# A change to a kernel

A Trainium2 kernel in raw Bass. Each change is traced through the code before it is run; then its result is given, and at the end why.

## The inputs

The reference program's inputs, by name, type and shape:

~~~text
x: float32 [32, 32, 256]
ctx_512: float32 [32, 257, 128]
L0_xattn_Wq: float32 [256, 256]
L0_xattn_bq: float32 [256]
L0_xattn_Wk: float32 [128, 256]
L0_xattn_bk: float32 [256]
L0_xattn_Wv: float32 [128, 256]
L0_xattn_bv: float32 [256]
L0_xattn_Wo: float32 [256, 256]
L0_xattn_bo: float32 [256]
L0_attn_gain: float32 []
L0_attn_w_q: float32 [256, 256]
L0_attn_w_k: float32 [256, 256]
L0_attn_w_v: float32 [256, 256]
L0_attn_w_o: float32 [256, 256]
L0_ffn_gate_w: float32 [8, 256]
L0_ffn_beta: float32 [8]
L0_ffn_gate_proj_w: float32 [8, 256, 512]
L0_ffn_up_proj_w: float32 [8, 256, 512]
L0_ffn_down_proj_w: float32 [8, 512, 256]
L0_ffn_shared_gate_w: float32 [1, 256, 512]
L0_ffn_shared_up_w: float32 [1, 256, 512]
L0_ffn_shared_down_w: float32 [1, 512, 256]
~~~

## The kernel

This version passes the check below. Parts that the changes do not touch are left out, as marked.

~~~python
import concourse.bass as bass
from concourse import mybir
from contextlib import ExitStack
F32 = mybir.dt.float32
F32R = mybir.dt.float32r
F16 = mybir.dt.float16
I32 = mybir.dt.int32
U32 = mybir.dt.uint32
ALU = mybir.AluOpType
ACT = mybir.ActivationFunctionType
AX = mybir.AxisListType
B, S, E = 32, 32, 256
LK, C = 257, 128
H, D = 16, 16
NE, M = 8, 512
P = 128
TOK = B * S
NT = TOK // P
SPT = P // S
G = 4
CB = 8
NCH = B // CB
CT = CB * S
LKP = LK + 1
TILES = (2 * TOK + NE * (P - 1)) // P
LN_EPS = 1e-5
MP_EPS = 1e-4
MP_MIX = 0.5 / (0.5 ** 2 + 0.5 ** 2) ** 0.5
ATT_SHIFT = -20.0
VW = S + 1
def perceiver_kernel(nc, a, out, xs_dram, ys_dram):
    ctx = ExitStack()
    with ctx:
        def sb(name, shape, dt=F32, stack=ctx):
            return stack.enter_context(nc.sbuf_tensor(name, shape, dt))
        def sem(name):
            return ctx.enter_context(nc.semaphore(name))
        bank = [ctx.enter_context(nc.psum_tensor(f"bank{i}", [P, 512], F32)) for i in range(8)]
        ident = sb("ident", [P, P])
        ident16 = sb("ident16", [P, P], F16)
        head_mask = sb("head_mask", [P, 8, 16])
        quad_mask = sb("quad_mask", [P, 4])
        tri = sb("tri", [P, P])
        ones = sb("ones", [P, P])
        iota_i = sb("iota_i", [P, 32], I32)
        iota_f = sb("iota_f", [P, 32])
        eps_ln = sb("eps_ln", [P, 1])
        shift_c = sb("shift_c", [P, 1])
        x = sb("x", [P, NT, E])
        xn = sb("xn", [P, NT, E])
        xnT = sb("xnT", [P, 2, TOK])
        acc = sb("acc", [P, NT, E])
        ln_st = sb("ln_st", [P, NT, 6])
        ln_mv = sb("ln_mv", [P, NT, 2])
        ln_rs = sb("ln_rs", [P, NT])
        wq = sb("wq", [P, 2, E])
# ... lines 57 to 116 left out
        bd = [sb(f"bd{i}", [P, 4, P], F32, sbk) for i in range(2)]
        rden = [sb(f"rden{i}", [P, 4], F32, sbk) for i in range(2)]
        oT = sb("oT", [P, 2, TOK], F32, sbk)
        sbk.close()
        sc = ExitStack()
        wdn = sb("wdn", [P, NE, 4, E], F32, sc)
        xrow = [sb(f"xrow{i}", [P, E], F32, sc) for i in range(2)]
        xT = [sb(f"xT{i}", [P, 2, P], F32, sc) for i in range(2)]
        sg = [sb(f"sg{i}", [P, M], F32, sc) for i in range(2)]
        hid = [sb(f"hid{i}", [P, M], F32, sc) for i in range(2)]
        hT = [sb(f"hT{i}", [P, 4, P], F32, sc) for i in range(2)]
        yrow = [sb(f"yrow{i}", [P, E], F32, sc) for i in range(2)]
        yg = [sb(f"yg{i}", [P, 2, E], F32, sc) for i in range(2)]
        lg = sb("lg", [P, NT, NE], F32, sc)
        sel = sb("sel", [P, NT, NE], F32, sc)
        top = sb("top", [P, NT, 8], F32, sc)
        tidx = sb("tidx", [P, NT, 8], U32, sc)
        tix = sb("tix", [P, 2, NT], F32, sc)
        oh = sb("oh", [P, 2, NT, NE], F32, sc)
        both = sb("both", [P, NT, NE], F32, sc)
        tmp = sb("tmp", [P, 2, NT, NE], F32, sc)
        gate = sb("gate", [P, 2, NT], F32, sc)
        before = sb("before", [P, NE, NT + 1], F32, sc)
# ... lines 140 to 144 left out
        tend = sb("tend", [P, NE + 1], F32, sc)
        cmpj = sb("cmpj", [P, 24, NE], F32, sc)
        te_f = sb("te_f", [P, 24], F32, sc)
        te_i = sb("te_i", [P, 24], I32, sc)
        sl_f = sb("sl_f", [P, 2, NT], F32, sc)
        sl_i = sb("sl_i", [P, 2, NT], I32, sc)
        sb("spacer", [P, 128], F32, sc)
        wgu = sb("wgu", [P, NE, 2, 2, M], F32, sc)
        sgu = sb("sgu", [P, 2, 2, M], F32, sc)
        sdn = sb("sdn", [P, 4, E], F32, sc)
        sc.close()
        def s_(names):
            return [sem(n) for n in names.split()]
        ld_x, ld_w, ld_m, ld_b, ld_s, ld_e, ld_d, zero_row, xs_zero = s_("ld_x ld_w ld_m ld_b ld_s ld_e ld_d zero_row xs_zero")
        ld_c = s_("ld_c0 ld_c1")
        pool_k, pool_c, dve_c, act_c = s_("pool_k pool_c dve_c act_c")
        ln_stat, ln_dev, ln_rows, ln_tr, ln_outA, ln_outV = s_("ln_stat ln_dev ln_rows ln_tr ln_outA ln_outV")
        res_bias = sem("res_bias")
        wkt_ps, wkt_ok, cl_ok, gwt_ok = s_("wkt_ps wkt_ok cl_ok gwt_ok")
        w4_sq, w4_rt, w4_n, w4_ps, w4_ok = s_("w4_sq w4_rt w4_n w4_ps w4_ok")
        Q_ps, q_out, q_his, q_los = s_("Q_ps q_out q_his q_los")
        QP_ps, qp_his, qp_los = s_("QP_ps qp_his qp_los")
        C_ps, c_his, c_los = s_("C_ps c_his c_los")
        V_ps, v_his, v_los = s_("V_ps v_his v_los")
        S_ps, mx, mxb, nmx, KB_ps, kb_out, exps, p_his, p_los, p_last = s_("S_ps mx mxb nmx KB_ps kb_out exps p_his p_los p_last")
        T_ps, t_out, U_ps, u_out = s_("T_ps t_out U_ps u_out")
        VL_ps, vl_out, heads_ok, CC_ps, cc_out, WO_ps, x2_ok = s_("VL_ps vl_out heads_ok CC_ps cc_out WO_ps x2_ok")
        QK_ps, qk_out, sq_ok, ss_ok, rt_ok, VT_ps, vt_out = s_("QK_ps qk_out sq_ok ss_ok rt_ok VT_ps vt_out")
        qkn_ok, qbA, qbP, SB_ps, exb, bd_ok, OB_ps, o_out, W2_ps, x3_ok = s_("qkn_ok qbA qbP SB_ps exb bd_ok OB_ps o_out W2_ps x3_ok")
        LG_ps, both_ok, RK_ps, gl_ok, ge_ok, te_ok, slot_ok, scat = s_("LG_ps both_ok RK_ps gl_ok ge_ok te_ok slot_ok scat")
        row_in, y_st, g_in = s_("row_in0 row_in1"), s_("y_st0 y_st1"), s_("g_in0 g_in1")
        XT_ps, xt_out, G_ps, GU_ps, silu_ok, hid_ok, HT_ps, ht_out, Y_ps, y_out = s_("XT_ps xt_out G_ps GU_ps silu_ok hid_ok HT_ps ht_out Y_ps y_out")
        o_ok, stored = s_("o_ok stored")
        N_SMALL, N_BIAS = 7, 4
        x_rows = a["x"].rearrange("b s e -> (b s) e").rearrange("(t p) e -> p t e", p=P)
        out_rows = out.rearrange("b s e -> (b s) e").rearrange("(t p) e -> p t e", p=P)
        c_rows = a["ctx_512"][:, 0:256, :].rearrange("b (t p) c -> p b t c", p=P)
        ps_s = bank[0:4]
        ps_t = bank[4:6]
        ps_x = bank[6]
        ps_u = bank[7]
        def wait(eng, s, v):
            if not isinstance(v, int) or v > 0:
                eng.wait_ge(s, v)
        def heads(v):
            return v.rearrange("p (h d) -> p h d", d=D)
        with nc.Block() as block:
            @block.sync
            def _(sp):
                sp.dma_start(x[:, 0:4, :], x_rows[:, 0:4, :]).then_inc(ld_x, 16)
                sp.dma_start(x[:, 4:8, :], x_rows[:, 4:8, :]).then_inc(ld_x, 16)
                sp.dma_start(wk[:, :], a["L0_xattn_Wk"]).then_inc(ld_w, 16)
                sp.dma_start(wq[:, :, :], a["L0_xattn_Wq"].rearrange("(k p) n -> p k n", p=P)).then_inc(ld_w, 16)
                sp.dma_start(wv[:, :], a["L0_xattn_Wv"]).then_inc(ld_w, 16)
                for dst, name in ((bq, "bq"), (bk, "bk")):
                    sp.dma_start(dst[:, :], a["L0_xattn_" + name].rearrange("(k p) -> p k", p=P), allow_slow_non_contiguous=True).then_inc(ld_w, 16)
                def context(c, h):
                    b0 = c * CB + 4 * h
                    for t in range(2):
                        sp.dma_start(cin[h][:, :, t, :], c_rows[:, bass.ds(b0, 4), t, :]).then_inc(ld_c[h], 16)
                    sp.dma_start(crow[h][:, :, :], a["ctx_512"][bass.ds(b0, 4), 256:257, :].rearrange("b a c -> a b c")).then_inc(ld_c[h], 16)
                context(0, 0)
                context(0, 1)
                sp.dma_start(last_all[:, :], a["ctx_512"][:, 256, :]).then_inc(ld_m, 16)
                sp.dma_start(gw[:, :], a["L0_ffn_gate_w"]).then_inc(ld_m, 16)
                for n, w in enumerate(("w_q", "w_k", "w_v", "w_o")):
                    sp.dma_start(wraw[:, n, :, :], a["L0_attn_" + w].rearrange("(o p) n -> p o n", p=P)).then_inc(ld_m, 16)
                sp.dma_start(wo[:, :, :], a["L0_xattn_Wo"].rearrange("(k p) n -> p k n", p=P)).then_inc(ld_m, 16)
                with sp.Fori(0, NCH - 1) as i:
                    for h in range(2):
                        sp.wait_ge(C_ps, i * CB + 4 * (h + 1))
                        context(i + 1, h)
                sp.wait_ge(WO_ps, NT)
                sp.dma_start(sgu[:, 0, :, :], a["L0_ffn_shared_gate_w"].rearrange("a (k p) m -> p (a k) m", p=P)).then_inc(ld_s, 16)
                sp.dma_start(sgu[:, 1, :, :], a["L0_ffn_shared_up_w"].rearrange("a (k p) m -> p (a k) m", p=P)).then_inc(ld_s, 16)
                sp.dma_start(sdn[:, :, :], a["L0_ffn_shared_down_w"].rearrange("a (k p) n -> p (a k) n", p=P)).then_inc(ld_s, 16)
                for e in range(NE):
                    sp.dma_start(wgu[:, e, 0, :, :], a["L0_ffn_gate_proj_w"][e].rearrange("(k p) m -> p k m", p=P)).then_inc(ld_e, 16)
                    sp.dma_start(wgu[:, e, 1, :, :], a["L0_ffn_up_proj_w"][e].rearrange("(k p) m -> p k m", p=P)).then_inc(ld_e, 16)
                sp.wait_ge(W2_ps, NT)
                for e in range(NE):
                    sp.dma_start(wdn[:, e, :, :], a["L0_ffn_down_proj_w"][e].rearrange("(k p) n -> p k n", p=P)).then_inc(ld_d, 16)
                def rows_in(n, s):
                    sp.dma_start(xrow[s][:, :], xs_dram[bass.ds(n * P, P), :]).then_inc(row_in[s], 16)
                def rows_out(n, s):
                    sp.wait_ge(y_out, n + 1 + NT)
                    sp.dma_start(ys_dram[bass.ds(n * P, P), :], yrow[s][:, :]).then_inc(y_st[s], 16)
                sp.wait_ge(scat, 16 * 2 * NT)
                rows_in(0, 0)
                rows_in(1, 1)
                for k in range(TILES):
                    if k + 2 < TILES:
                        sp.wait_ge(XT_ps, k + 1)
                        rows_in(k + 2, k % 2)
                    rows_out(k, k % 2)
                for t in range(NT):
                    sp.wait_ge(o_ok, t + 1)
                    sp.dma_start(out_rows[:, t, :], acc[:, t, :]).then_inc(stored, 16)
                sp.wait_ge(stored, 16 * NT)
            @block.gpsimd
            def _(pool):
                n = [0]
                def link(ins):
                    n[0] += 1
                    ins.then_inc(pool_c, 1)
                    pool.wait_ge(pool_c, n[0])
                for ap, v in ((ones, 1.0), (ident, 0.0), (tri, 1.0), (quad_mask, 1.0), (eps_ln, LN_EPS), (shift_c, ATT_SHIFT)):
                    link(pool.memset(ap[:, :], v))
                link(pool.memset(head_mask[:, :, :], 1.0))
# ... lines 254 to 261 left out
                link(pool.affine_select(out=quad_mask[:, :], in_=quad_mask[:, :], compare_op=ALU.is_ge, fill=0.0,
                                        base=S - 1, pattern=[[S, 4]], channel_multiplier=-1))
                link(pool.affine_select(out=tri[:, :], in_=tri[:, :], compare_op=ALU.is_ge, fill=0.0,
                                        base=-1, pattern=[[1, P]], channel_multiplier=-1))
                pool.iota(iota_i[:, :], pattern=[[1, 32]], base=0, channel_multiplier=0).then_inc(pool_k, 1)
                pool.dma_start(bv[:, :], a["L0_xattn_bv"].partition_broadcast(P)).then_inc(ld_b, 16)
                pool.dma_start(bo[:, :], a["L0_xattn_bo"].partition_broadcast(P)).then_inc(ld_b, 16)
                pool.dma_start(beta[:, :], a["L0_ffn_beta"].partition_broadcast(P)).then_inc(ld_b, 16)
                pool.dma_start(gain[:, :], a["L0_attn_gain"].partition_broadcast(P)).then_inc(ld_b, 16)
                pool.memset(acc[:, 0, :], 0.0).then_inc(zero_row, 1)
                pool.wait_ge(zero_row, 1)
                for j in range(TILES):
                    pool.dma_start(xs_dram[j * P:(j + 1) * P, :], acc[:, 0, :]).then_inc(xs_zero, 16)
                pool.wait_ge(ln_rows, NT)
                pool.wait_ge(ld_b, 16 * N_BIAS)
                for t in range(NT):
                    pool.tensor_tensor(out=x[:, t, :], in0=x[:, t, :], in1=bo[:, :], op=ALU.add).then_inc(res_bias, 1)
                def split(c, j):
                    g = c * CB + j
                    pool.wait_ge(exps, g * G + G)
                    wait(pool, T_ps, (g - 1) * 2)
                    pool.tensor_copy(stats[:, bass.ds(g, 1), 1, :],
                                     prob[j % 4][:, :, 256:257].rearrange("p g a -> p a g")).then_inc(p_last, 1)
                    pool.tensor_scalar(out=p_hi[j % 2][:, :, :], in0=prob[j % 4][:, :, 0:256], scalar1=1.0, scalar2=0.0,
                                       op0=ALU.mult, op1=ALU.add).then_inc(p_his, 1)
                    pool.wait_ge(p_his, g + 1)
                    pool.tensor_tensor(out=p_lo[j % 2][:, :, :], in0=prob[j % 4][:, :, 0:256], in1=p_hi[j % 2][:, :, :],
                                       op=ALU.subtract).then_inc(p_los, 1)
# ... lines 290 to 298 left out
                for t in range(NT):
                    pool.wait_ge(qkn_ok, t + 1)
                    wait(pool, SB_ps, 2 * (t - 1))
                    for b in (2, 3):
                        last = pool.tensor_scalar(out=qb[t % 2][:, :, b, :], in0=qn[t % 2][:, :].rearrange("p (h n) -> p h n", h=2),
                                                  scalar1=quad_mask[:, b:b + 1], scalar2=1.0, op0=ALU.mult, op1=ALU.mult)
                    last.then_inc(qbP, 1)
                pool.wait_ge(slot_ok, 1)
                pool.wait_ge(xs_zero, 16 * TILES)
                for t in range(NT):
                    for r in range(2):
                        pool.indirect_dma_start(xs_dram, bass.IndirectOffsetOnAxis(ap=sl_i[:, r, t:t + 1], axis=0),
                                                xn[:, t, :], None).then_inc(scat, 16)
                pool.wait_ge(y_st[0], 16 * (TILES // 2 + 1))
                pool.wait_ge(y_st[1], 16 * (TILES // 2))
                for t in range(NT):
                    wait(pool, o_ok, t - 1)
                    for r in range(2):
                        pool.indirect_dma_start(yg[t % 2][:, r, :], None, ys_dram,
                                                bass.IndirectOffsetOnAxis(ap=sl_i[:, r, t:t + 1], axis=0)).then_inc(g_in[t % 2], 16)
            @block.scalar
            def _(act):
                def copy(o, i):
                    return act.activation(o, i, ACT.Copy)
                def layer_norm(k, banks):
                    act.wait_ge(ln_stat, k + 1)
                    act.activation(ln_rs[:, :], ln_mv[:, :, 1], ACT.Sqrt, bias=eps_ln[:, 0:1]).then_inc(ln_dev, 1)
                    for h in range(2):
                        act.wait_ge(ln_tr, 4 * k + 2 * h + 1)
                        copy(xnT[:, 0, h * 512:(h + 1) * 512], banks[2 * h][:, :]).then_inc(ln_outA, 1)
                act.wait_ge(pool_k, 1)
                layer_norm(0, bank)
                act.wait_ge(w4_sq, 1)
# ... lines 332 to 338 left out
                def q_hi_(c):
                    act.wait_ge(q_out, 2 * c + 2)
                    copy(q_hi[:, :, :], q_f[:, :, :]).then_inc(q_his, 1)
                def c_hi_(c, j):
                    g = c * CB + j
                    act.wait_ge(C_ps, g + 1)
                    wait(act, S_ps, 2 * (g - 3))
                    copy(cT_hi[j % 4][:, 0:LK], ps_x[:, 0:LK]).then_inc(c_his, 1)
                def v_hi_(c, j):
                    g = c * CB + j
                    act.wait_ge(V_ps, g + 1)
                    copy(v_hi[j][:, :, :], ps_x[:, :].rearrange("p (t n) -> p t n", t=2)).then_inc(v_his, 1)
                def qp_view(t, p):
                    g, h0 = p // 2, 2 * (p % 2)
                    return t[:, :, g, h0:h0 + 2, :].rearrange("f b h q -> f h b q")
                def qp_hi_(c, p):
                    act.wait_ge(QP_ps, c * CB + p + 1)
                    if p == 0:
                        wait(act, S_ps, 2 * CB * c)
                    copy(qp_view(qp_hi, p), ps_s[p % 4][:, :].rearrange("f (h b q) -> f h b q", h=2, b=CB)).then_inc(qp_his, 1)
                def exp_(c, j, half):
                    n = c * CB + j
                    act.wait_ge(nmx, 2 * n + half + 1)
                    if half == 0:
                        wait(act, p_los, n - 3)
                        wait(act, p_last, n - 3)
                    for g in (2 * half, 2 * half + 1):
                        act.activation(prob[j % 4][:, g, :], ps_s[g][:, 0:LK], ACT.Exp, bias=negmax[j % 4][:, g:g + 1],
                                       accum_out=stats[:, bass.ds(n, 1), 0, g:g + 1]).then_inc(exps, 1)
                def step(c, j, ahead):
                    if j + 2 < CB:
                        exp_(c, j + 2, 0)
                    if j + 3 < CB:
                        c_hi_(c, j + 3)
                    if j + 2 < CB:
                        exp_(c, j + 2, 1)
                    if j + 3 < CB:
                        v_hi_(c, j + 3)
# ... lines 377 to 435 left out
                act.wait_ge(gl_ok, 1)
                act.activation(gate[:, :, :], gate[:, :, :], ACT.Exp, scale=-1.0).then_inc(ge_ok, 1)
                def silu(q):
                    s = q % 2
                    act.wait_ge(G_ps, q + 1)
                    wait(act, hid_ok, q - 1)
                    act.activation(sg[s][:, :], bank[2 * s][:, :], ACT.Silu).then_inc(silu_ok, 1)
                def hidden(q):
                    act.wait_ge(HT_ps, q + 1)
                    wait(act, Y_ps, q - 1)
                    copy(hT[q % 2][:, :, :], bank[5][:, :].rearrange("p (k n) -> p k n", k=4)).then_inc(ht_out, 1)
# ... lines 447 to 457 left out
            def _(dve):
                n = [0]
                def link(ins):
                    n[0] += 1
                    ins.then_inc(dve_c, 1)
                    dve.wait_ge(dve_c, n[0])
                def tt(o, i0, i1, op):
                    return dve.tensor_tensor(out=o, in0=i0, in1=i1, op=op)
                def layer_norm(k, banks, ready):
# ... lines 467 to 475 left out
                    for t in range(NT):
                        dve.tensor_scalar(out=xn[:, t, :], in0=x[:, t, :], scalar1=ln_mv[:, t, 0:1], scalar2=ln_rs[:, t:t + 1],
                                          op0=ALU.subtract, op1=ALU.mult).then_inc(ln_rows, 1)
                    for h in range(2):
                        dve.wait_ge(ln_tr, 4 * k + 2 * h + 2)
                        dve.tensor_copy(xnT[:, 1, h * 512:(h + 1) * 512], banks[2 * h + 1][:, :]).then_inc(ln_outV, 1)
                def x_in(t):
                    if t == 0:
                        dve.wait_ge(ld_x, 32)
                layer_norm(0, bank, x_in)
                dve.wait_ge(pool_k, 1)
                dve.tensor_copy(iota_f[:, :], iota_i[:, :]).then_inc(dve_c, 1)
                link(dve.tensor_copy(ident16[:, :], ident[:, :]))
# ... lines 489 to 493 left out
                link(last)
                dve.wait_ge(ld_w, 80)
                link(dve.tensor_copy(wv_hi[:, :], wv[:, :]))
                link(tt(wv_lo[:, :], wv[:, :], wv_hi[:, :].bitcast(F32), ALU.subtract))
# ... lines 498 to 508 left out
                def q_out_(c):
# ... lines 510 to 513 left out
                    for h in range(2):
                        dve.tensor_scalar(out=q_f[:, h, :], in0=ps_u[:, h * CT:(h + 1) * CT], scalar1=bq[:, h:h + 1],
                                          scalar2=float(D) ** -0.5, op0=ALU.add, op1=ALU.mult).then_inc(q_out, 1)
                    dve.wait_ge(q_his, c + 1)
                    tt(q_lo[:, :, :], q_f[:, :, :], q_hi[:, :, :].bitcast(F32), ALU.subtract).then_inc(q_los, 1)
                def c_lo_(c, j):
                    dve.wait_ge(c_his, c * CB + j + 1)
                    tt(cT_lo[j % 4][:, 0:LK], ps_x[:, 0:LK], cT_hi[j % 4][:, 0:LK].bitcast(F32), ALU.subtract).then_inc(c_los, 1)
                def v_lo_(c, j):
                    dve.wait_ge(v_his, c * CB + j + 1)
                    tt(v_lo[j][:, :, :], ps_x[:, :].rearrange("p (t n) -> p t n", t=2), v_hi[j][:, :, :], ALU.subtract).then_inc(v_los, 1)
                def qp_view(t, p):
                    g, h0 = p // 2, 2 * (p % 2)
                    return t[:, :, g, h0:h0 + 2, :].rearrange("f b h q -> f h b q")
                def qp_lo_(c, p):
                    dve.wait_ge(qp_his, c * CB + p + 1)
                    for h in range(2):
                        last = tt(qp_view(qp_lo, p)[:, h, :, :], ps_s[p % 4][:, h * CT:(h + 1) * CT].rearrange("f (b q) -> f b q", b=CB),
                                  qp_view(qp_hi, p)[:, h, :, :].bitcast(F32), ALU.subtract)
                    last.then_inc(qp_los, 1)
# ... lines 534 to 556 left out
                def t_out_(c, j, kt):
                    g = c * CB + j
                    dve.wait_ge(T_ps, 2 * g + kt + 1)
                    wait(dve, U_ps, g - 1)
                    dve.tensor_copy(pT[j % 2][:, kt, :, :].rearrange("p s n -> p (s n)").bitcast(U32),
                                    ps_t[kt][:, :].bitcast(U32)).then_inc(t_out, 1)
# ... lines 563 to 571 left out
                def step(c, j):
                    if j + 2 < CB:
                        max_(c, j + 2, 0)
                    t_out_(c, j, 0)
                    if j + 2 < CB:
                        max_(c, j + 2, 1)
                    t_out_(c, j, 1)
                    if j + 3 < CB:
                        c_lo_(c, j + 3)
                    u_out_(c, j)
                    if j + 3 < CB:
                        v_lo_(c, j + 3)
                def prelude(c, tail):
# ... lines 585 to 606 left out
                    if tail:
                        step(c - 1, CB - 1)
                    step(c, 0)
                    step(c, 1)
                dve.wait_ge(ld_m, 16 * N_SMALL)
                dve.wait_ge(ld_b, 16 * N_BIAS)
                dve.wait_ge(xs_zero, 16 * TILES)
                for w in range(4):
                    tt(wsq[:, 2 * w:2 * w + 2, :], wraw[:, w, :, :], wraw[:, w, :, :], ALU.mult).then_inc(dve_c, 1)
                n[0] += 4
                dve.wait_ge(dve_c, n[0])
                dve.tensor_reduce(wss[:, :, :], wsq.rearrange("p (w o) n -> p w o n", o=2), axis=AX.X, op=ALU.add).then_inc(w4_sq, 1)
                dve.wait_ge(w4_rt, 1)
                link(dve.tensor_scalar(out=wsc[:, :, :], in0=wsc[:, :, :], scalar1=E ** -0.5, scalar2=MP_EPS, op0=ALU.mult, op1=ALU.add))
                link(dve.reciprocal(wsc[:, :, :], wsc[:, :, :]))
                link(dve.tensor_scalar(out=wsc[:, :, :], in0=wsc[:, :, :], scalar1=gain[:, 0:1], scalar2=E ** -0.5, op0=ALU.mult, op1=ALU.mult))
                for w in range(4):
                    for o in range(2):
                        dve.tensor_scalar(out=wraw[:, w, o, :], in0=wraw[:, w, o, :], scalar1=wsc[:, w, o:o + 1], scalar2=None,
                                          op0=ALU.mult).then_inc(w4_n, 1)
                dve.wait_ge(wkt_ps, 2)
                dve.tensor_copy(gwT[:, :, :], bank[5][:, 0:16].rearrange("p (k e) -> p k e", k=2)).then_inc(gwt_ok, 1)
                link(dve.tensor_copy(clT[:, :], bank[5][:, 32:64]))
                dve.tensor_copy(clb[:, :, :], clT[:, :].rearrange("p (b a) -> p b a", a=1).to_broadcast([P, B, S])).then_inc(cl_ok, 1)
                prelude(0, False)
                with dve.Fori(0, NCH - 1) as i:
# ... lines 633 to 648 left out
                for t in range(NT):
                    dve.wait_ge(VL_ps, t + 1)
                    tt(heads(vl[t % 2][:, :]), heads(bank[t % 4][:, 0:E]),
                       sp_tok[:, 1, t, :].rearrange("p (h a) -> p h a", a=1).to_broadcast([P, H, D]), ALU.mult).then_inc(vl_out, 1)
                    dve.wait_ge(vl_out, t + 1)
                    link(tt(acc[:, t, :], acc[:, t, :], vl[t % 2][:, :], ALU.add))
                    link(tt(heads(acc[:, t, :]), heads(acc[:, t, :]),
                            rsum[:, t, :].rearrange("p (h a) -> p h a", a=1).to_broadcast([P, H, D]), ALU.mult))
                    tt(acc[:, t, :], acc[:, t, :], bv[:, :], ALU.add).then_inc(heads_ok, 1)
                dve.wait_ge(res_bias, NT)
                def x2_(t):
                    dve.wait_ge(WO_ps, t + 1)
                    tt(x[:, t, :], x[:, t, :], bank[t % 4][:, 0:E], ALU.add).then_inc(x2_ok, 1)
                    dve.wait_ge(x2_ok, t + 1)
                layer_norm(1, bank, x2_)
                link(dve.memset(vT[:, :, :, S:VW], 1.0))
                link(dve.memset(vT[:, :, B:B + 2, 0:S], 0.0))
                for t in range(NT):
                    dve.wait_ge(sq_ok, t + 1)
                    dve.tensor_reduce(ss[:, t, :], sq[t % 2][:, :].rearrange("p (h d) -> p h d", d=D), axis=AX.X, op=ALU.add).then_inc(ss_ok, 1)
                dve.wait_ge(rt_ok, 1)
                link(dve.tensor_scalar(out=rn[:, :, :], in0=rn[:, :, :], scalar1=D ** -0.5, scalar2=MP_EPS, op0=ALU.mult, op1=ALU.add))
# ... lines 671 to 680 left out
                def mask_(u):
                    dve.wait_ge(exb, u + 1)
                    wait(dve, OB_ps, u - 1)
                    tt(bd[u % 2][:, :, :], ex[u % 2][:, :, :],
                       head_mask[:, :, :].rearrange("p n (a k) -> p a (n k)", a=1).to_broadcast([P, 4, P]), ALU.mult).then_inc(bd_ok, 1)
                def o_(u):
                    t, h = u // 2, u % 2
                    dve.wait_ge(OB_ps, u + 1)
                    blk = bank[4 + u % 4][:, 0:4 * 3 * VW].rearrange("p (b n) -> p b n", b=4)
                    link(dve.reciprocal(rden[u % 2][:, :], blk[:, :, S]))
                    tt(oT[:, h, t * P:(t + 1) * P].rearrange("p (b s) -> p b s", b=4), blk[:, :, 0:S],
                       rden[u % 2][:, :].rearrange("p (b a) -> p b a", a=1).to_broadcast([P, 4, S]), ALU.mult).then_inc(o_out, 1)
                norm_(0)
                norm_(1)
# ... lines 695 to 705 left out
                def x3_(t):
                    dve.wait_ge(W2_ps, t + 1)
                    link(tt(xn[:, t, :], xn[:, t, :], bank[t % 4][:, 0:E], ALU.add))
                    dve.scalar_tensor_tensor(out=x[:, t, :], in0=xn[:, t, :], scalar=MP_MIX, in1=x[:, t, :], op0=ALU.mult,
                                             op1=ALU.add).then_inc(x3_ok, 1)
                    dve.wait_ge(x3_ok, t + 1)
                layer_norm(2, bank, x3_)
# ... lines 713 to 725 left out
                link(last)
                tt(both[:, :, :], oh[:, 0, :, :], oh[:, 1, :, :], ALU.add).then_inc(both_ok, 1)
                for r in range(2):
                    last = tt(tmp[:, r, :, :], oh[:, r, :, :], lg[:, :, :], ALU.mult)
                link(last)
                dve.tensor_reduce(gate[:, :, :], tmp[:, :, :, :], axis=AX.X, op=ALU.add).then_inc(gl_ok, 1)
                link(dve.memset(cz[:, :, 0:1], 0.0))
                link(dve.memset(cm[:, :, :], 1.0))
# ... lines 734 to 744 left out
                link(dve.tensor_scalar(out=sel[:, 1, :], in0=tend[:, 0:NE], scalar1=float(P), scalar2=None, op0=ALU.mult))
                link(tt(slot[:, :, :], before[:, :, 0:NT].rearrange("p e t -> p t e"), sel[:, 1:2, :].to_broadcast([P, NT, NE]), ALU.add))
                link(tt(slot[:, :, :], slot[:, :, :], bank[4][:, 128:192].rearrange("p (t e) -> p t e", t=NT), ALU.add))
                for r in range(2):
                    last = tt(tmp[:, r, :, :], oh[:, r, :, :], slot[:, :, :], ALU.mult)
                link(last)
                link(dve.tensor_reduce(sl_f[:, :, :], tmp[:, :, :, :], axis=AX.X, op=ALU.add))
                dve.tensor_copy(sl_i[:, :, :], sl_f[:, :, :]).then_inc(slot_ok, 1)
                link(tt(cmpj[:, :, :], iota_f[:, 0:24].rearrange("p (j a) -> p j a", a=1).to_broadcast([P, 24, NE]),
                        tend[:, 1:NE + 1].rearrange("p (a e) -> p a e", a=1).to_broadcast([P, 24, NE]), ALU.is_ge))
                link(dve.tensor_reduce(te_f[:, :], cmpj[:, :, :], axis=AX.X, op=ALU.add))
                dve.tensor_scalar(out=te_i[:, :], in0=te_f[:, :], scalar1=float(NE - 1), scalar2=None, op0=ALU.min).then_inc(te_ok, 1)
                dve.wait_ge(ge_ok, 1)
                link(dve.tensor_scalar(out=gate[:, :, :], in0=gate[:, :, :], scalar1=1.0, scalar2=None, op0=ALU.add))
                link(dve.reciprocal(gate[:, :, :], gate[:, :, :]))
                def up(q):
                    s = q % 2
                    dve.wait_ge(silu_ok, q + 1)
                    dve.wait_ge(GU_ps, q + 1)
                    wait(dve, HT_ps, q - 1)
                    tt(hid[s][:, :], sg[s][:, :], bank[2 * s + 1][:, :], ALU.mult).then_inc(hid_ok, 1)
                def xt_(k):
                    dve.wait_ge(XT_ps, k + 1)
                    dve.tensor_copy(xT[k % 2][:, :, :], bank[4][:, 0:256].rearrange("p (k n) -> p k n", k=2)).then_inc(xt_out, 1)
                def y_(q):
                    s = q % 2
                    dve.wait_ge(Y_ps, q + 1)
                    if q < NT:
                        tt(acc[:, q, :], x[:, q, :], bank[6 + s][:, 0:E], ALU.add).then_inc(y_out, 1)
                    else:
                        wait(dve, y_st[s], (q - NT) // 2 * 16)
                        dve.tensor_copy(yrow[s][:, :], bank[6 + s][:, 0:E]).then_inc(y_out, 1)
                up(0)
                for q in range(NT - 1):
                    up(q + 1)
                    y_(q)
                y_(NT - 1)
                xt_(0)
                xt_(1)
                up(NT)
                for k in range(TILES):
                    if k + 2 < TILES:
                        xt_(k + 2)
                    if k + 1 < TILES:
                        up(NT + k + 1)
                    y_(NT + k)
                for t in range(NT):
                    dve.wait_ge(g_in[t % 2], 32 * (t // 2 + 1))
                    link(dve.scalar_tensor_tensor(out=acc[:, t, :], in0=yg[t % 2][:, 0, :], scalar=gate[:, 0, t:t + 1], in1=acc[:, t, :],
                                                  op0=ALU.mult, op1=ALU.add))
                    dve.scalar_tensor_tensor(out=acc[:, t, :], in0=yg[t % 2][:, 1, :], scalar=gate[:, 1, t:t + 1], in1=acc[:, t, :],
                                             op0=ALU.mult, op1=ALU.add).then_inc(o_ok, 1)
            @block.tensor
            def _(pe):
                def mm(o, l, r, first=True, last=True):
                    return pe.matmul(o, l, r, start=first, stop=last)
                def layer_norm(k, banks):
                    for h in range(2):
                        pe.wait_ge(ln_rows, NT * k + 4 * h + 4)
                        for f in range(2):
                            for t in range(4):
                                last = pe.transpose(banks[2 * h + f][:, t * P:(t + 1) * P], xn[:, 4 * h + t, f * P:(f + 1) * P], ident[:, :])
                            last.then_inc(ln_tr, 1)
                pe.wait_ge(pool_k, 1)
                pe.wait_ge(ld_w, 80)
                for k in range(2):
                    last = pe.transpose(bank[4][:, k * P:(k + 1) * P], wk[:, k * P:(k + 1) * P], ident[:, :])
                last.then_inc(wkt_ps, 1)
                layer_norm(0, bank)
                pe.wait_ge(ld_m, 16 * N_SMALL)
                for k in range(2):
                    pe.transpose(bank[5][:, 8 * k:8 * k + 8], gw[:, k * P:(k + 1) * P], ident[0:NE, 0:NE])
                pe.transpose(bank[5][:, 32:64], last_all[:, :], ident[0:B, 0:B]).then_inc(wkt_ps, 1)
                pe.wait_ge(w4_n, 8)
                pe.wait_ge(ln_outA, 2)
# ... lines 820 to 827 left out
                def split3(o, l_hi, l_lo, r_hi, r_lo):
                    mm(o, l_hi, r_hi, True, False)
                    mm(o, l_hi, r_lo, False, False)
                    return mm(o, l_lo, r_hi, False, True)
                def q_(c):
                    wait(pe, u_out, (c - 1) * CB + CB - 2)
                    for h in range(2):
                        for k in range(2):
                            last = mm(ps_u[:, h * CT:(h + 1) * CT], wq[:, k, h * P:(h + 1) * P], xnT[:, k, bass.ds(c * CT, CT)], k == 0, k == 1)
                    last.then_inc(Q_ps, 1)
                def kb_(c):
                    pe.wait_ge(q_out, 2 * c + 2)
                    for t in range(2):
                        for k in range(2):
                            last = mm(ps_u[:, t * H + 8 * k:t * H + 8 * k + 8], q_f[:, k, t * P:(t + 1) * P], bkm[:, k, :])
                    last.then_inc(KB_ps, 1)
                def c_(c, j):
                    if j % 4 == 0:
                        pe.wait_ge(ld_c[j // 4], (c + 1) * 48)
                    wait(pe, v_los, c * CB + j)
                    for t in range(2):
                        pe.transpose(ps_x[:, t * P:(t + 1) * P], cin[j // 4][:, j % 4, t, :], ident[:, :])
                    pe.transpose(ps_x[:, 256:257], crow[j // 4][0:1, j % 4, :], ident[0:1, 0:1]).then_inc(C_ps, 1)
                def v_(c, j):
                    pe.wait_ge(c_his, c * CB + j + 1)
                    pe.wait_ge(c_los, c * CB + j + 1)
                    for t in range(2):
                        k = slice(t * P, (t + 1) * P)
                        last = split3(ps_x[:, t * E:(t + 1) * E], cT_hi[j % 4][:, k], cT_lo[j % 4][:, k], wv_hi[:, :], wv_lo[:, :])
                    last.then_inc(V_ps, 1)
# ... lines 858 to 904 left out
                def step(c, j):
                    if j + 2 < CB:
                        s_half(c, j + 2, 0)
                    t_(c, j, 0)
                    if j + 2 < CB:
                        s_half(c, j + 2, 1)
                    t_(c, j, 1)
                    if j + 3 < CB:
                        c_(c, j + 3)
                    u_(c, j)
                    if j + 3 < CB:
                        v_(c, j + 3)
# ... lines 917 to 1021 left out
                def expert(k):
                    te[k] = pe.value_load(te_i[0:1, k:k + 1], min_val=0, max_val=NE - 1)
                def up_half(q, n):
                    s = q % 2
                    if n == 0:
                        wait(pe, silu_ok, q - 1)
                        if q >= NT:
                            pe.wait_ge(xt_out, q - NT + 1)
                    else:
                        wait(pe, hid_ok, q - 1)
                    for k in range(2):
                        if q < NT:
                            l, r = xnT[:, k, q * P:(q + 1) * P], sgu[:, n, k, :]
                        else:
                            l = xT[s][:, k, :]
                            r = wgu[:, bass.ds(te[q - NT], 1), n, k, :].rearrange("p a m -> p (a m)")
                        last = mm(bank[2 * s + n][:, :], l, r, k == 0, k == 1)
                    last.then_inc(G_ps if n == 0 else GU_ps, 1)
                def hidden(q):
                    pe.wait_ge(hid_ok, q + 1)
                    wait(pe, ht_out, q)
                    for k in range(4):
                        last = pe.transpose(bank[5][:, k * P:(k + 1) * P], hid[q % 2][:, k * P:(k + 1) * P], ident[:, :])
                    last.then_inc(HT_ps, 1)
                def down(q):
                    s = q % 2
                    pe.wait_ge(ht_out, q + 1)
                    wait(pe, y_out, q - 1)
                    for k in range(4):
                        if q < NT:
                            r = sdn[:, k, :]
                        else:
                            r = wdn[:, bass.ds(te[q - NT], 1), k, :].rearrange("p a m -> p (a m)")
                        last = mm(bank[6 + s][:, 0:E], hT[s][:, k, :], r, k == 0, k == 3)
                    last.then_inc(Y_ps, 1)
                def rows(k):
                    pe.wait_ge(row_in[k % 2], (k // 2 + 1) * 16)
                    wait(pe, xt_out, k)
                    for f in range(2):
                        last = pe.transpose(bank[4][:, f * P:(f + 1) * P], xrow[k % 2][:, f * P:(f + 1) * P], ident[:, :])
                    last.then_inc(XT_ps, 1)
                pe.wait_ge(ld_s, 16 * 3)
                up_half(0, 0)
                up_half(0, 1)
                pe.wait_ge(both_ok, 1)
                mm(bank[4][:, 64:128], ones[:, :], both[:, :, :].rearrange("p t e -> p (t e)"))
# ... lines 1068 to 1078 left out
                rows(1)
                pe.wait_ge(ld_e, 16 * 2 * NE)
                up_half(NT, 0)
                expert(1)
                up_half(NT, 1)
                pe.wait_ge(ld_d, 16 * NE)
                for k in range(TILES):
                    q = NT + k
# ... lines 1087 to 1096 left out
_INS = ['x', 'ctx_512', 'L0_xattn_Wq', 'L0_xattn_bq', 'L0_xattn_Wk', 'L0_xattn_bk', 'L0_xattn_Wv', 'L0_xattn_bv',
# ... lines 1098 to 1100 left out
def kernel(**inputs):
# ... lines 1102 to 1105 left out
    nc = _bacc.Bacc("TRN2", target_bir_lowering=False, num_devices=1)
    arrays, aps = {}, {}
    for name in _INS:
        v = _np.ascontiguousarray(inputs[name])
        if v.ndim == 0:
            v = v.reshape(1)
        arrays[f"in_{name}"] = v
        aps[name] = nc.dram_tensor(f"in_{name}", v.shape, _mybir.dt.from_np(v.dtype), kind="ExternalInput").ap()
    out = nc.dram_tensor("out_0", (B, S, E), F32, kind="ExternalOutput").ap()
    xs = nc.dram_tensor("routed_rows", [TILES * P, E], F32).ap()
    ys = nc.dram_tensor("expert_rows", [TILES * P, E], F32).ap()
    perceiver_kernel(nc, aps, out, xs, ys)
    r = _run(nc, [arrays], core_ids=[0])
    return r.results[0]["out_0"]
~~~

## The check

Each version is built for the chip and then run in the instruction-level simulator with its race detector on. The run must end, and the outputs must be finite and agree with the reference within bounds. A version can fail by a data race, a semaphore race, a deadlock, NaN or inf, wrong values, a read of memory that it has not written, or a refusal by the build. The simulator fills memory that was never written with NaN and refuses most reads of bytes that still belong to an earlier tile.

## Change 1, to the kernel above

~~~diff
--- before.py
+++ after.py
@@ -28,7 +28,9 @@
 MP_MIX = 0.5 / (0.5 ** 2 + 0.5 ** 2) ** 0.5
 ATT_SHIFT = -20.0
 VW = S + 1
-def perceiver_kernel(nc, a, out, xs_dram, ys_dram):
+RW = E + 8
+NR = 4
+def perceiver_kernel(nc, a, out, xs_dram):
     ctx = ExitStack()
     with ctx:
         def sb(name, shape, dt=F32, stack=ctx):
@@ -47,7 +49,9 @@
         eps_ln = sb("eps_ln", [P, 1])
         shift_c = sb("shift_c", [P, 1])
         x = sb("x", [P, NT, E])
-        xn = sb("xn", [P, NT, E])
+        xrows = sb("xrows", [P, NT, RW])
+        xn = xrows[:, :, 0:E]
+        pad_row = sb("pad_row", [P, RW])
         xnT = sb("xnT", [P, 2, TOK])
         acc = sb("acc", [P, NT, E])
         ln_st = sb("ln_st", [P, NT, 6])
@@ -120,13 +124,14 @@
         sbk.close()
         sc = ExitStack()
         wdn = sb("wdn", [P, NE, 4, E], F32, sc)
-        xrow = [sb(f"xrow{i}", [P, E], F32, sc) for i in range(2)]
+        xrow = [sb(f"xrow{i}", [P, RW], F32, sc) for i in range(NR)]
+        ghit = [sb(f"ghit{i}", [P, 2], F32, sc) for i in range(2)]
+        gsel = [sb(f"gsel{i}", [P, 1], F32, sc) for i in range(2)]
         xT = [sb(f"xT{i}", [P, 2, P], F32, sc) for i in range(2)]
         sg = [sb(f"sg{i}", [P, M], F32, sc) for i in range(2)]
         hid = [sb(f"hid{i}", [P, M], F32, sc) for i in range(2)]
         hT = [sb(f"hT{i}", [P, 4, P], F32, sc) for i in range(2)]
         yrow = [sb(f"yrow{i}", [P, E], F32, sc) for i in range(2)]
-        yg = [sb(f"yg{i}", [P, 2, E], F32, sc) for i in range(2)]
         lg = sb("lg", [P, NT, NE], F32, sc)
         sel = sb("sel", [P, NT, NE], F32, sc)
         top = sb("top", [P, NT, 8], F32, sc)
@@ -148,14 +153,14 @@
         te_i = sb("te_i", [P, 24], I32, sc)
         sl_f = sb("sl_f", [P, 2, NT], F32, sc)
         sl_i = sb("sl_i", [P, 2, NT], I32, sc)
-        sb("spacer", [P, 128], F32, sc)
+        sb("spacer", [P, 640], F32, sc)
         wgu = sb("wgu", [P, NE, 2, 2, M], F32, sc)
         sgu = sb("sgu", [P, 2, 2, M], F32, sc)
         sdn = sb("sdn", [P, 4, E], F32, sc)
         sc.close()
         def s_(names):
             return [sem(n) for n in names.split()]
-        ld_x, ld_w, ld_m, ld_b, ld_s, ld_e, ld_d, zero_row, xs_zero = s_("ld_x ld_w ld_m ld_b ld_s ld_e ld_d zero_row xs_zero")
+        ld_x, ld_w, ld_m, ld_b, ld_s, ld_e, ld_d, xs_pad = s_("ld_x ld_w ld_m ld_b ld_s ld_e ld_d xs_pad")
         ld_c = s_("ld_c0 ld_c1")
         pool_k, pool_c, dve_c, act_c = s_("pool_k pool_c dve_c act_c")
         ln_stat, ln_dev, ln_rows, ln_tr, ln_outA, ln_outV = s_("ln_stat ln_dev ln_rows ln_tr ln_outA ln_outV")
@@ -172,12 +177,13 @@
         QK_ps, qk_out, sq_ok, ss_ok, rt_ok, VT_ps, vt_out = s_("QK_ps qk_out sq_ok ss_ok rt_ok VT_ps vt_out")
         qkn_ok, qbA, qbP, SB_ps, exb, bd_ok, OB_ps, o_out, W2_ps, x3_ok = s_("qkn_ok qbA qbP SB_ps exb bd_ok OB_ps o_out W2_ps x3_ok")
         LG_ps, both_ok, RK_ps, gl_ok, ge_ok, te_ok, slot_ok, scat = s_("LG_ps both_ok RK_ps gl_ok ge_ok te_ok slot_ok scat")
-        row_in, y_st, g_in = s_("row_in0 row_in1"), s_("y_st0 y_st1"), s_("g_in0 g_in1")
+        row_in = s_("row_in0 row_in1 row_in2 row_in3")
+        g_hit, g_sel, added, info_ok = s_("g_hit g_sel added info_ok")
         XT_ps, xt_out, G_ps, GU_ps, silu_ok, hid_ok, HT_ps, ht_out, Y_ps, y_out = s_("XT_ps xt_out G_ps GU_ps silu_ok hid_ok HT_ps ht_out Y_ps y_out")
-        o_ok, stored = s_("o_ok stored")
+        stored = sem("stored")
         N_SMALL, N_BIAS = 7, 4
         x_rows = a["x"].rearrange("b s e -> (b s) e").rearrange("(t p) e -> p t e", p=P)
-        out_rows = out.rearrange("b s e -> (b s) e").rearrange("(t p) e -> p t e", p=P)
+        out_rows = out[0:TOK, :].rearrange("(t p) e -> p t e", p=P)
         c_rows = a["ctx_512"][:, 0:256, :].rearrange("b (t p) c -> p b t c", p=P)
         ps_s = bank[0:4]
         ps_t = bank[4:6]
@@ -210,6 +216,9 @@
                 for n, w in enumerate(("w_q", "w_k", "w_v", "w_o")):
                     sp.dma_start(wraw[:, n, :, :], a["L0_attn_" + w].rearrange("(o p) n -> p o n", p=P)).then_inc(ld_m, 16)
                 sp.dma_start(wo[:, :, :], a["L0_xattn_Wo"].rearrange("(k p) n -> p k n", p=P)).then_inc(ld_m, 16)
+                sp.wait_ge(pool_k, 3)
+                sp.dma_start(xs_dram.rearrange("(j p) e -> p j e", p=P),
+                             pad_row[:, :].rearrange("p (a e) -> p a e", a=1).to_broadcast([P, TILES, RW])).then_inc(xs_pad, 16)
                 with sp.Fori(0, NCH - 1) as i:
                     for h in range(2):
                         sp.wait_ge(C_ps, i * CB + 4 * (h + 1))
@@ -224,22 +233,21 @@
                 sp.wait_ge(W2_ps, NT)
                 for e in range(NE):
                     sp.dma_start(wdn[:, e, :, :], a["L0_ffn_down_proj_w"][e].rearrange("(k p) n -> p k n", p=P)).then_inc(ld_d, 16)
-                def rows_in(n, s):
-                    sp.dma_start(xrow[s][:, :], xs_dram[bass.ds(n * P, P), :]).then_inc(row_in[s], 16)
-                def rows_out(n, s):
-                    sp.wait_ge(y_out, n + 1 + NT)
-                    sp.dma_start(ys_dram[bass.ds(n * P, P), :], yrow[s][:, :]).then_inc(y_st[s], 16)
-                sp.wait_ge(scat, 16 * 2 * NT)
-                rows_in(0, 0)
-                rows_in(1, 1)
-                for k in range(TILES):
-                    if k + 2 < TILES:
-                        sp.wait_ge(XT_ps, k + 1)
-                        rows_in(k + 2, k % 2)
-                    rows_out(k, k % 2)
-                for t in range(NT):
-                    sp.wait_ge(o_ok, t + 1)
+                def rows_in(n):
+                    sp.dma_start(xrow[n % NR][:, :], xs_dram[n * P:(n + 1) * P, :]).then_inc(row_in[n % NR], 16)
+                for t in range(NT):
+                    sp.wait_ge(y_out, t + 1)
                     sp.dma_start(out_rows[:, t, :], acc[:, t, :]).then_inc(stored, 16)
+                    if t == NT // 2:
+                        sp.wait_ge(scat, 16 * 2 * NT)
+                        for n in range(NR):
+                            rows_in(n)
+                for n in range(NR, TILES):
+                    sp.wait_ge(XT_ps, n - NR + 1)
+                    sp.wait_ge(g_hit, n - NR + 1)
+                    sp.wait_ge(added, 16 * (n - NR + 1))
+                    rows_in(n)
+                sp.wait_ge(added, 16 * TILES)
                 sp.wait_ge(stored, 16 * NT)
             @block.gpsimd
             def _(pool):
@@ -268,10 +276,9 @@
                 pool.dma_start(bo[:, :], a["L0_xattn_bo"].partition_broadcast(P)).then_inc(ld_b, 16)
                 pool.dma_start(beta[:, :], a["L0_ffn_beta"].partition_broadcast(P)).then_inc(ld_b, 16)
                 pool.dma_start(gain[:, :], a["L0_attn_gain"].partition_broadcast(P)).then_inc(ld_b, 16)
-                pool.memset(acc[:, 0, :], 0.0).then_inc(zero_row, 1)
-                pool.wait_ge(zero_row, 1)
-                for j in range(TILES):
-                    pool.dma_start(xs_dram[j * P:(j + 1) * P, :], acc[:, 0, :]).then_inc(xs_zero, 16)
+                pool.iota(xrows[:, :, E:E + 1].bitcast(I32), pattern=[[P, NT], [0, 1]], base=0, channel_multiplier=1).then_inc(pool_k, 1)
+                link(pool.memset(pad_row[:, :], 0.0))
+                pool.iota(pad_row[:, E:E + 1].bitcast(I32), pattern=[[1, 1]], base=TOK, channel_multiplier=1).then_inc(pool_k, 1)
                 pool.wait_ge(ln_rows, NT)
                 pool.wait_ge(ld_b, 16 * N_BIAS)
                 for t in range(NT):
@@ -304,18 +311,18 @@
                                                   scalar1=quad_mask[:, b:b + 1], scalar2=1.0, op0=ALU.mult, op1=ALU.mult)
                     last.then_inc(qbP, 1)
                 pool.wait_ge(slot_ok, 1)
-                pool.wait_ge(xs_zero, 16 * TILES)
+                pool.wait_ge(xs_pad, 16)
+                pool.wait_ge(info_ok, 1)
                 for t in range(NT):
                     for r in range(2):
                         pool.indirect_dma_start(xs_dram, bass.IndirectOffsetOnAxis(ap=sl_i[:, r, t:t + 1], axis=0),
-                                                xn[:, t, :], None).then_inc(scat, 16)
-                pool.wait_ge(y_st[0], 16 * (TILES // 2 + 1))
-                pool.wait_ge(y_st[1], 16 * (TILES // 2))
-                for t in range(NT):
-                    wait(pool, o_ok, t - 1)
-                    for r in range(2):
-                        pool.indirect_dma_start(yg[t % 2][:, r, :], None, ys_dram,
-                                                bass.IndirectOffsetOnAxis(ap=sl_i[:, r, t:t + 1], axis=0)).then_inc(g_in[t % 2], 16)
+                                                xrows[:, t, :], None).then_inc(scat, 16)
+                pool.wait_ge(stored, 16 * NT)
+                for n in range(TILES):
+                    pool.wait_ge(y_out, NT + n + 1)
+                    wait(pool, added, 16 * n)
+                    pool.indirect_dma_start(out, bass.IndirectOffsetOnAxis(ap=xrow[n % NR][:, E:E + 1].bitcast(I32), axis=0),
+                                            yrow[n % 2][:, :], None, compute_op=ALU.add).then_inc(added, 16)
             @block.scalar
             def _(act):
                 def copy(o, i):
@@ -610,7 +617,6 @@
                     step(c, 1)
                 dve.wait_ge(ld_m, 16 * N_SMALL)
                 dve.wait_ge(ld_b, 16 * N_BIAS)
-                dve.wait_ge(xs_zero, 16 * TILES)
                 for w in range(4):
                     tt(wsq[:, 2 * w:2 * w + 2, :], wraw[:, w, :, :], wraw[:, w, :, :], ALU.mult).then_inc(dve_c, 1)
                 n[0] += 4
@@ -750,13 +756,15 @@
                 link(last)
                 link(dve.tensor_reduce(sl_f[:, :, :], tmp[:, :, :, :], axis=AX.X, op=ALU.add))
                 dve.tensor_copy(sl_i[:, :, :], sl_f[:, :, :]).then_inc(slot_ok, 1)
+                dve.wait_ge(ge_ok, 1)
+                link(dve.tensor_scalar(out=gate[:, :, :], in0=gate[:, :, :], scalar1=1.0, scalar2=None, op0=ALU.add))
+                dve.wait_ge(pool_k, 3)
+                dve.tensor_copy(xrows[:, :, E + 1:E + 3], tidx[:, :, 0:2])
+                dve.reciprocal(xrows[:, :, E + 3:E + 5].rearrange("p t r -> p r t"), gate[:, :, :]).then_inc(info_ok, 1)
                 link(tt(cmpj[:, :, :], iota_f[:, 0:24].rearrange("p (j a) -> p j a", a=1).to_broadcast([P, 24, NE]),
                         tend[:, 1:NE + 1].rearrange("p (a e) -> p a e", a=1).to_broadcast([P, 24, NE]), ALU.is_ge))
                 link(dve.tensor_reduce(te_f[:, :], cmpj[:, :, :], axis=AX.X, op=ALU.add))
                 dve.tensor_scalar(out=te_i[:, :], in0=te_f[:, :], scalar1=float(NE - 1), scalar2=None, op0=ALU.min).then_inc(te_ok, 1)
-                dve.wait_ge(ge_ok, 1)
-                link(dve.tensor_scalar(out=gate[:, :, :], in0=gate[:, :, :], scalar1=1.0, scalar2=None, op0=ALU.add))
-                link(dve.reciprocal(gate[:, :, :], gate[:, :, :]))
                 def up(q):
                     s = q % 2
                     dve.wait_ge(silu_ok, q + 1)
@@ -766,14 +774,21 @@
                 def xt_(k):
                     dve.wait_ge(XT_ps, k + 1)
                     dve.tensor_copy(xT[k % 2][:, :, :], bank[4][:, 0:256].rearrange("p (k n) -> p k n", k=2)).then_inc(xt_out, 1)
+                    row = xrow[k % NR]
+                    dve.scalar_tensor_tensor(out=ghit[k % 2][:, :], in0=row[:, E + 1:E + 3], scalar=te_f[:, k:k + 1], in1=row[:, E + 3:E + 5],
+                                             op0=ALU.is_equal, op1=ALU.mult).then_inc(g_hit, 1)
                 def y_(q):
                     s = q % 2
                     dve.wait_ge(Y_ps, q + 1)
                     if q < NT:
                         tt(acc[:, q, :], x[:, q, :], bank[6 + s][:, 0:E], ALU.add).then_inc(y_out, 1)
                     else:
-                        wait(dve, y_st[s], (q - NT) // 2 * 16)
-                        dve.tensor_copy(yrow[s][:, :], bank[6 + s][:, 0:E]).then_inc(y_out, 1)
+                        k = q - NT
+                        dve.tensor_reduce(gsel[s][:, :], ghit[s][:, :], axis=AX.X, op=ALU.add).then_inc(g_sel, 1)
+                        wait(dve, added, 16 * (k - 1))
+                        dve.wait_ge(g_sel, k + 1)
+                        dve.tensor_scalar(out=yrow[s][:, :], in0=bank[6 + s][:, 0:E], scalar1=gsel[s][:, 0:1], scalar2=None,
+                                          op0=ALU.mult).then_inc(y_out, 1)
                 up(0)
                 for q in range(NT - 1):
                     up(q + 1)
@@ -788,12 +803,6 @@
                     if k + 1 < TILES:
                         up(NT + k + 1)
                     y_(NT + k)
-                for t in range(NT):
-                    dve.wait_ge(g_in[t % 2], 32 * (t // 2 + 1))
-                    link(dve.scalar_tensor_tensor(out=acc[:, t, :], in0=yg[t % 2][:, 0, :], scalar=gate[:, 0, t:t + 1], in1=acc[:, t, :],
-                                                  op0=ALU.mult, op1=ALU.add))
-                    dve.scalar_tensor_tensor(out=acc[:, t, :], in0=yg[t % 2][:, 1, :], scalar=gate[:, 1, t:t + 1], in1=acc[:, t, :],
-                                             op0=ALU.mult, op1=ALU.add).then_inc(o_ok, 1)
             @block.tensor
             def _(pe):
                 def mm(o, l, r, first=True, last=True):
@@ -1055,10 +1064,10 @@
                         last = mm(bank[6 + s][:, 0:E], hT[s][:, k, :], r, k == 0, k == 3)
                     last.then_inc(Y_ps, 1)
                 def rows(k):
-                    pe.wait_ge(row_in[k % 2], (k // 2 + 1) * 16)
+                    pe.wait_ge(row_in[k % NR], (k // NR + 1) * 16)
                     wait(pe, xt_out, k)
                     for f in range(2):
-                        last = pe.transpose(bank[4][:, f * P:(f + 1) * P], xrow[k % 2][:, f * P:(f + 1) * P], ident[:, :])
+                        last = pe.transpose(bank[4][:, f * P:(f + 1) * P], xrow[k % NR][:, f * P:(f + 1) * P], ident[:, :])
                     last.then_inc(XT_ps, 1)
                 pe.wait_ge(ld_s, 16 * 3)
                 up_half(0, 0)
@@ -1111,9 +1120,8 @@
             v = v.reshape(1)
         arrays[f"in_{name}"] = v
         aps[name] = nc.dram_tensor(f"in_{name}", v.shape, _mybir.dt.from_np(v.dtype), kind="ExternalInput").ap()
-    out = nc.dram_tensor("out_0", (B, S, E), F32, kind="ExternalOutput").ap()
-    xs = nc.dram_tensor("routed_rows", [TILES * P, E], F32).ap()
-    ys = nc.dram_tensor("expert_rows", [TILES * P, E], F32).ap()
-    perceiver_kernel(nc, aps, out, xs, ys)
+    out = nc.dram_tensor("out_0", (TOK + P, E), F32, kind="ExternalOutput").ap()
+    xs = nc.dram_tensor("routed_rows", [TILES * P, RW], F32).ap()
+    perceiver_kernel(nc, aps, out, xs)
     r = _run(nc, [arrays], core_ids=[0])
-    return r.results[0]["out_0"]
+    return r.results[0]["out_0"][0:TOK].reshape(B, S, E)
~~~

### Trace

1. The hunks in order.
- Constants: RW = 264, NR = 4, and `ys_dram` goes.
- `xn` becomes a view of `xrows` [P, NT, 264], and `pad_row` is new.
- `xrow` gets four slots of 264 columns. `ghit` and `gsel` get two slots each, and `yg` goes.
- The spacer grows to 640.
- `zero_row`, `xs_zero`, `y_st`, `g_in` and `o_ok` go. `xs_pad`, `g_hit`, `g_sel`, `added`, `info_ok` and four `row_in` come.
- SP gets a pad DMA, early output stores and a new refill loop.
- Pool gets two iotas, a memset, a wider scatter and accumulating scatters into `out`.
- DVE loses the wait on `xs_zero` and the closing loop over `acc`, moves the gate work, writes columns E+1 to E+4, computes `ghit` in `xt_` and reduces it in `y_`.
- PE indexes `xrow` by NR. `out` gets 1152 rows.

2. Can the early waits deadlock? SP waits `pool_k` at 3. Pool raises it with the old iota, the `xrows` iota and the `pad_row` iota, all before `pool.wait_ge(ln_rows, NT)`. The memset of `pad_row` is linked, so the iota over column E comes after it. Other engines wait for 1, which the first iota reaches. The removed DVE wait on `xs_zero` protected `acc[:, 0, :]` while it was a zero source; the source is now `pad_row`, written only on Pool before the DMA. This closes.

3. Is the order between padding and scatter kept? TILES = (2048 + 1016) // 128 = 23. One DMA writes 23 * 128 rows and raises `xs_pad` by 16; Pool waits for 16, so all of it has landed. It also waits for `slot_ok` and `info_ok`. The DVE copy of `tidx` has no increment of its own, but the reciprocal behind it carries `info_ok`, and the DVE queue is strict FIFO. Its source `gate` is linked. Both write fp32 in SBUF, which is legal.

4. Who writes all the 264 columns of `xrows` that the scatter reads? LayerNorm writes 0 to 255, the iota 256, the `tidx` copy 257 and 258, and the reciprocal 259 and 260. No printed line writes 261 to 263. The scatter carries them to `xs_dram` and then to `xrow`. No arithmetic reads them: transposes read 0 to 255, and `ghit` reads 257 to 260. This is a read of unwritten bytes that only moves them, so it is a possible G or E. Whether a pure copy is refused is not settled by the code.

5. Are the output indices unique within one DMA? A tile belongs to one expert, and a token's two choices differ, so real rows are distinct. Padding row p carries TOK + p = 1024 + p, distinct from tokens and from the others, at most 1151 < 1152. The Trainium skill's DMA page demands unique indices in one scatter and a semaphore between accumulates. `wait(pool, added, 16 * n)` gives the second, and `pool.wait_ge(stored, 16 * NT)` puts the base stores first. Rows 1024 to 1151 get no base store; the accumulate reads them, and the return slice drops them. This is a second soft spot, dependent on how an output tensor starts.

6. Do the row slots recycle safely? `rows_in(4)` waits for `XT_ps` 1, `g_hit` 1 and `added` 16, so the transpose, gate read and index read of tile 0 have finished. In the middle, n = 10 waits for 7, 7 and 112; the last, n = 22, waits for 19, 19 and 304. PE waits `row_in[22 % 4]` at (5 + 1) * 16 = 96, the sixth load of slot 2. These counts agree.

7. Does `added` create a cycle? `xt_(k + 2)` needs row k + 2, hence `added` of tile k - 2. That tile's `y_` is issued before iteration k. The base stores have `scat` in their middle, but `scat` needs `xs_pad`, raised by an earlier SP DMA, and routing, which DVE finishes before the shared `y_`. `yrow[k % 2]` waits for 16 * (k - 1), which covers tile k - 2. No cycle appears.

8. Is the `ghit` slot still tile k's when `y_` reads it? The writer is `out=ghit[k % 2][:, :]` inside `xt_(k)`; the reader is `dve.tensor_reduce(gsel[s][:, :], ghit[s][:, :], ...)` inside `y_(NT + k)`, with s = (8 + k) % 2 = k % 2. DVE issues `xt_(0)` (slot 0), `xt_(1)` (slot 1), `up(8)`. Trip k = 0 then issues `xt_(2)` (slot 0), `up(9)`, `y_(8)`, which reads slot 0. That slot was overwritten by tile 2. Trip k = 10 writes `xt_(12)` into slot 0 before `y_(18)` reads slot 0 for tile 10. Only tiles 21 and 22 keep their own value, as no `xt_` is issued at k = 21 or 22. Two slots suffice for `xT`, whose consumer is the upward matmul, but not for a value consumed in `y_`.

9. Is the read at least ordered behind `xt_(2)`'s write? The write raises `g_hit`, and no DVE instruction waits on `g_hit`; SP alone does. The reduce comes after the waits of `up(9)` and `Y_ps` 9. `silu_ok` 10 goes back to `G_ps` 10, whose matmul needs `xt_out` 2, raised in `xt_(1)`. `GU_ps` 10 and `HT_ps` 8 need `hid_ok` values from `up(8)` or earlier. `Y_ps` 9 needs `ht_out` 9, which needs `hid_ok` 9 from `up(8)`, issued before `xt_(2)`. The PE main loop is partly left out; no printed PE wait connects this chain with the `ghit` write of `xt_(2)`. `added` is not waited on at k = 0.

10. Does queue order on DVE supply that edge? The Vector engine page of the Trainium skill warns that the DRAIN does not make a same-engine read-after-write safe and that a semaphore is needed. It also measured that one intervening DVE op removes the staleness, and `up(9)` intervenes, so a chip might read tile 2's value steadily. A detector that goes by semaphores still sees an unordered write and read of `ghit[0]`. The kernel's own `link` calls and `dve.wait_ge(g_sel, k + 1)` order such pairs by a semaphore; this pair has nothing.

11. Remaining places. `gsel` is ordered by `g_sel`, and its reuse follows in FIFO order behind the scale of tile k - 2, whose `y_out` led to the awaited `added`. `te_f` is linked before `xt_`. The unclamped value 8 of surplus tiles matches no expert, and padding has gate 0. The multiply by `gsel` reads one tensor from PSUM and writes SBUF, which is legal.

12. Weighing. The `ghit` overwrite is certain on every schedule: if the run reaches the end, tile 0 is scaled by tile 2's gates and the values are wrong. Before that end, the same pair is an unordered DVE write and read at the first routed tile, so a race report should come first. The unwritten columns 261 to 263 and the padding rows of `out` are weaker candidates. The forecast is a data race on `ghit`, with wrong values behind it.

Verdict before the run: it fails with a data race (chance of passing: 5 in 100).

### Result

The version read memory that it had not written, or went out of bounds.

~~~text
RuntimeError: Attempt to read data for sbuf tensor xrows (id: 17) accessed memory that's partially uninitialized
~~~

## Trying a fix

Step 4 found it: the message's partially uninitialized `xrows` is the source of the 264-column scatter, and columns 261 to 263 lack a writer. Zero them. Rows 1024 to 1151 of `out` (step 5) need a base store. The `ghit` fault of steps 8 to 10 gets slots and a wait.

~~~diff
--- before.py
+++ after.py
@@ -126,5 +126,5 @@
         wdn = sb("wdn", [P, NE, 4, E], F32, sc)
         xrow = [sb(f"xrow{i}", [P, RW], F32, sc) for i in range(NR)]
-        ghit = [sb(f"ghit{i}", [P, 2], F32, sc) for i in range(2)]
+        ghit = [sb(f"ghit{i}", [P, 2], F32, sc) for i in range(NR)]
         gsel = [sb(f"gsel{i}", [P, 1], F32, sc) for i in range(2)]
         xT = [sb(f"xT{i}", [P, 2, P], F32, sc) for i in range(2)]
@@ -220,4 +220,5 @@
                 sp.dma_start(xs_dram.rearrange("(j p) e -> p j e", p=P),
                              pad_row[:, :].rearrange("p (a e) -> p a e", a=1).to_broadcast([P, TILES, RW])).then_inc(xs_pad, 16)
+                sp.dma_start(out[TOK:TOK + P, :], pad_row[:, 0:E]).then_inc(stored, 16)
                 with sp.Fori(0, NCH - 1) as i:
                     for h in range(2):
@@ -249,5 +250,5 @@
                     rows_in(n)
                 sp.wait_ge(added, 16 * TILES)
-                sp.wait_ge(stored, 16 * NT)
+                sp.wait_ge(stored, 16 * (NT + 1))
             @block.gpsimd
             def _(pool):
@@ -277,4 +278,5 @@
                 pool.dma_start(beta[:, :], a["L0_ffn_beta"].partition_broadcast(P)).then_inc(ld_b, 16)
                 pool.dma_start(gain[:, :], a["L0_attn_gain"].partition_broadcast(P)).then_inc(ld_b, 16)
+                link(pool.memset(xrows[:, :, E + 5:RW], 0.0))
                 pool.iota(xrows[:, :, E:E + 1].bitcast(I32), pattern=[[P, NT], [0, 1]], base=0, channel_multiplier=1).then_inc(pool_k, 1)
                 link(pool.memset(pad_row[:, :], 0.0))
@@ -318,5 +320,5 @@
                         pool.indirect_dma_start(xs_dram, bass.IndirectOffsetOnAxis(ap=sl_i[:, r, t:t + 1], axis=0),
                                                 xrows[:, t, :], None).then_inc(scat, 16)
-                pool.wait_ge(stored, 16 * NT)
+                pool.wait_ge(stored, 16 * (NT + 1))
                 for n in range(TILES):
                     pool.wait_ge(y_out, NT + n + 1)
@@ -776,5 +778,5 @@
                     dve.tensor_copy(xT[k % 2][:, :, :], bank[4][:, 0:256].rearrange("p (k n) -> p k n", k=2)).then_inc(xt_out, 1)
                     row = xrow[k % NR]
-                    dve.scalar_tensor_tensor(out=ghit[k % 2][:, :], in0=row[:, E + 1:E + 3], scalar=te_f[:, k:k + 1], in1=row[:, E + 3:E + 5],
+                    dve.scalar_tensor_tensor(out=ghit[k % NR][:, :], in0=row[:, E + 1:E + 3], scalar=te_f[:, k:k + 1], in1=row[:, E + 3:E + 5],
                                              op0=ALU.is_equal, op1=ALU.mult).then_inc(g_hit, 1)
                 def y_(q):
@@ -785,5 +787,6 @@
                     else:
                         k = q - NT
-                        dve.tensor_reduce(gsel[s][:, :], ghit[s][:, :], axis=AX.X, op=ALU.add).then_inc(g_sel, 1)
+                        dve.wait_ge(g_hit, k + 1)
+                        dve.tensor_reduce(gsel[s][:, :], ghit[k % NR][:, :], axis=AX.X, op=ALU.add).then_inc(g_sel, 1)
                         wait(dve, added, 16 * (k - 1))
                         dve.wait_ge(g_sel, k + 1)
~~~

All 264 columns and all 1152 output rows now have a writer before they are read. `stored` reaches 16 * 9 = 144, which SP and Pool both await. `xt_(k + 4)` reuses a `ghit` slot only after `y_(NT + k)` waited for `g_sel`, and `g_hit` orders the reduce. New risks are two more small tensors near the space limit, and a fault hidden in left-out lines or in the accumulating scatter. Passing is the likelier outcome. Chance of passing: 77 in 100.

The patched version passed the check.

The run confirms that the patched version passes; it was not run on a chip. The memset writes the three columns that the message concerns; as nothing computes with them, it only satisfies the check and changes no result. The four `ghit` slots mend the overwrite that the code shows. The wait on `g_hit` orders the reduce directly, though the printed waits on `Y_ps`, `ht_out`, `HT_ps` and `hid_ok` already lead back to `up(NT + k)`, which DVE issues after `xt_(k)`. No run tested either alone. "need a base store" is unproven: the return slice drops rows 1024 to 1151, so their values do not matter. The price is that store, the linked Pool memset, two slots and one DVE wait per tile. The change's purpose stays.

## Why change 1 failed

The deciding rule is the check's own: a DMA's read of unwritten SBUF is refused, even if the DMA only moves the bytes. Before the change, the scatter took `xn[:, t, :]` from a separate 256-column tensor, which LayerNorm writes in full. A chip would not be harmed by this fault, since the transposes, the index and the gate instruction read none of the three columns.

The trace in hindsight. Step 4 reached the cause, then left it open with "Whether a pure copy is refused is not settled by the code", although the check lists a read of unwritten memory as a failure. The indirect DMA reads its whole source operand.

Step 12 ranked this as weaker and put the race first. The printed waits show the reverse order. `rows_in(0)` follows `sp.wait_ge(scat, 16 * 2 * NT)`, that is 256, so all 16 scatters precede any load of `xrow` and hence `xt_(0)`. The incomplete read is met on every schedule before `ghit` is touched.

The slot arithmetic of step 8 holds: `xt_(2)` overwrites `ghit[0]` before tile 0's reduce. Whether the detector would have reported a race there, as step 10 assumed, or the run would have ended in wrong values was not run.

Step 2 is wrong that the other engines wait for `pool_k` at 1 only: DVE also waits for 3 before it writes columns 257 to 260. The three iotas reach that count too, so its conclusion stands.

Step 11 gives a wrong reason for the reuse of `gsel`: the wait on `added` at 16 * (k - 1) stands after the reduce that overwrites the slot. The wait that covers it is the one on `Y_ps`, since `down(q)` waits for `y_out` at q - 1, which the scale of tile k - 2 raises.

To carry over. When a row is widened with extra columns and then moved whole by a DMA, list the writer of every column, padding included. Under this check an unwritten column that is only copied is already a failure, and it ranks by when the DMA runs, not by who later uses the data.
